# A change to a kernel

A Trainium2 kernel in raw Bass. Each change is traced through the code before it is run; then its result is given, and at the end why.

## The inputs

From the reference program:

~~~python
kernel_name = 'mk_pixart_seq_d4_seqx_r8_3ad432'
~~~

The reference program's inputs, by name, type and shape:

~~~text
x: float32 [128, 64, 128]
cond_1024: float32 [128, 128]
ctx_1024: float32 [128, 64, 128]
mask_BxS2_bf0: bool [128, 64]
L0_xcond_ln_gamma: float32 [128]
L0_xcond_ln_beta: float32 [128]
L0_xcond_Wq: float32 [128, 128]
L0_xcond_Wk: float32 [128, 128]
L0_xcond_Wv: float32 [128, 128]
L0_xcond_router_W: float32 [384, 3]
L0_xcond_router_b: float32 [3]
L0_xcond_e_w1: float32 [3, 384, 256]
L0_xcond_e_b1: float32 [3, 256]
L0_xcond_e_w2: float32 [3, 256, 128]
L0_xcond_e_b2: float32 [3, 128]
L0_xcond_gate_w1: float32 [384, 128]
L0_xcond_gate_b1: float32 [128]
L0_xcond_gate_w2: float32 [128, 128]
L0_xcond_gate_b2: float32 [128]
L0_xcond_out_w: float32 [128, 128]
L0_xcond_out_b: float32 [128]
L1_xcond_ada_w: float32 [128, 768]
L1_xcond_ada_b: float32 [768]
L1_xcond_qkv_w: float32 [128, 384]
L1_xcond_qkv_b: float32 [384]
L1_xcond_sa_proj_w: float32 [128, 128]
L1_xcond_sa_proj_b: float32 [128]
L1_xcond_q_w: float32 [128, 128]
L1_xcond_q_b: float32 [128]
L1_xcond_kv_w: float32 [128, 256]
L1_xcond_kv_b: float32 [256]
L1_xcond_ca_proj_w: float32 [128, 128]
L1_xcond_ca_proj_b: float32 [128]
L1_xcond_fc1_w: float32 [128, 512]
L1_xcond_fc1_b: float32 [512]
L1_xcond_fc2_w: float32 [512, 128]
L1_xcond_fc2_b: float32 [128]
L2_xcond_W_mod: float32 [128, 768]
L2_xcond_b_mod: float32 [768]
L2_xcond_W_qkv: float32 [128, 384]
L2_xcond_b_qkv: float32 [384]
L2_xcond_W_proj: float32 [128, 128]
L2_xcond_b_proj: float32 [128]
L2_xcond_W_qc: float32 [128, 128]
L2_xcond_b_qc: float32 [128]
L2_xcond_W_kvc: float32 [128, 256]
L2_xcond_b_kvc: float32 [256]
L2_xcond_W_cproj: float32 [128, 128]
L2_xcond_b_cproj: float32 [128]
L2_xcond_W_mlp1: float32 [128, 512]
L2_xcond_b_mlp1: float32 [512]
L2_xcond_W_mlp2: float32 [512, 128]
L2_xcond_b_mlp2: float32 [128]
L3_xcond_ln1_w: float32 [256, 128]
L3_xcond_ln1_b: float32 [256]
L3_xcond_ln2_w: float32 [256, 128]
L3_xcond_ln2_b: float32 [256]
L3_xcond_ln3_w: float32 [256, 128]
L3_xcond_ln3_b: float32 [256]
L3_xcond_qkv_w: float32 [384, 128]
L3_xcond_sa_out_w: float32 [128, 128]
L3_xcond_q_w: float32 [128, 128]
L3_xcond_k_w: float32 [128, 128]
L3_xcond_v_w: float32 [128, 128]
L3_xcond_ca_out_w: float32 [128, 128]
L3_xcond_ffn_w1: float32 [512, 128]
L3_xcond_ffn_b1: float32 [512]
L3_xcond_ffn_w2: float32 [128, 512]
L3_xcond_ffn_b2: float32 [128]
~~~

## The kernel

This version passes the check below. Parts that the changes do not touch are left out, as marked.

~~~python
from contextlib import ExitStack
import concourse.bass as bass
import numpy as np
from concourse import mybir
F32 = mybir.dt.float32
U8 = mybir.dt.uint8
ALU = mybir.AluOpType
ACT = mybir.ActivationFunctionType
AX_X = mybir.AxisListType.X
D = 128
S = 64
B = 128
GB = 4
T = GB * S
NG = B // GB
# ... lines 16 to 21 stand in the diff
HOP, PE_HOP, LEAD = 0.07, 0.22, 30.0
EXP_TABLE, SILU_TABLE, GELU_TABLE, TANH_TABLE = range(4)
TT = T // 128
NH = 16
HD = D // NH
RG = 4
JH = NH // RG
HP = NH // 2
PV = 2 * HD
FC = 4
NE = 3
# ... lines 33 to 40 stand in the diff
for _name, _n in [("L0_xcond_ln_gamma", 1), ("L0_xcond_ln_beta", 1), ("L0_xcond_e_b1", 6), ("L0_xcond_e_b2", 3),
                  ("L0_xcond_gate_b1", 1), ("L0_xcond_gate_b2", 1), ("L0_xcond_out_b", 1),
# ... lines 43 to 50 left out
K_ID, K_CEN, K_AVG, K_MASK, K_COS, K_SIN, K_EPS, K_ONE = 0, 128, 256, 384, 388, 452, 516, 518
# ... lines 52 to 71 left out
class Steps:
    def __init__(self, known):
        self.known = known
        self.found, self.count, self.sem = {}, {}, {}
    def start(self, sems):
        self.sem = sems
        self.count = {e: 0 for e in sems}
    def tick(self, engine, *names):
        self.count[engine] += 1
        for n in names:
            assert n not in self.found, n
            self.found[n] = (engine, self.count[engine])
        return self.sem[engine], 1
    def done(self, *name):
# ... lines 86 to 97 stand in the diff
        bank_free, holder = [0.0] * BANKS, [None] * BANKS
        table = EXP_TABLE
        ready, waiting, next_of, left = [], {}, {}, {}
        for p in pieces:
            waiting[p.name] = len(p.after)
            for a in p.after:
                next_of.setdefault(a, []).append(p)
# ... lines 105 to 111 stand in the diff
            for p in ready:
# ... lines 113 to 126 left out
            (start, _), p, banks = best
# ... lines 128 to 134 stand in the diff
            at = 0
# ... lines 136 to 154 left out
        left, out = list(range(BANKS)), []
        for _, n in takes:
# ... lines 157 to 163 left out
def build(nc, io, known):
    st = Steps(known)
    tick, done = st.tick, st.done
    with ExitStack() as ctx:
        def sb(name, shape, dt=F32):
            return ctx.enter_context(nc.sbuf_tensor(name, shape, dt))
        def sem(name):
            return ctx.enter_context(nc.semaphore(name))
        pair = [ctx.enter_context(nc.psum_tensor(f"pair{i}", [128, 1024], F32)) for i in range(BANKS // 2)]
# ... lines 173 to 179 stand in the diff
        w0e2 = sb("w0e2", [128, NE, 2, D])
        w0g1, w0g2, w0o = sb("w0g1", [128, 3, D]), sb("w0g2", [128, D]), sb("w0o", [128, D])
        w1 = {n: sb("w1" + n, [128, k, D]) for n, k in (("qkv", 3), ("proj", 1), ("q", 1), ("kv", 2), ("cproj", 1), ("fc1", 4), ("fc2", 4))}
        w2 = {n: sb("w2" + n, [128, k, D]) for n, k in (("qkv", 3), ("proj", 1), ("q", 1), ("kv", 2), ("cproj", 1), ("fc1", 4), ("fc2", 4))}
        w3 = {n: sb("w3" + n, [128, k, D]) for n, k in (("qkv", 3), ("proj", 1), ("q", 1), ("kv", 2), ("cproj", 1), ("fc1", 4), ("fc2", 4), ("rot", 4))}
        table = sb("table", [128, NM, B])
        mask8 = sb("mask8", [128, B // 2, S], U8)
        buffers = {}
        class Group:
            def __init__(self, n):
                self.n, self.stream = n, n % NS
                def own(name, shape, dt=F32):
                    key = f"{name}{self.stream}"
                    if key not in buffers:
                        buffers[key] = sb(key, shape, dt)
# ... lines 195 to 201 stand in the diff
                self.rot, self.oT = own("rot", [128, T]), own("oT", [128, T])
# ... lines 203 to 207 left out
                halves = self.wide[:].rearrange("p c t -> p (c t)").rearrange("p (a n) -> p a n", a=2)
# ... lines 209 to 219 stand in the diff
        G0, G1 = groups[0:2]
# ... lines 221 to 223 left out
        ident = konst[:, K_ID:K_ID + 128]
        center = konst[:, K_CEN:K_CEN + 128]
        average = konst[:, K_AVG:K_AVG + 128]
        def col(name, i=0):
# ... lines 228 to 252 stand in the diff
            if len(v.shape) == 2:
                v = v.rearrange("e r -> (e r)")
            return cols[:, a:a + n], v.rearrange("(n p) -> p n", p=128)
        def chunks_in(t, name, rows=1):
            v = io[name]
            dst = t[:, :, :] if len(t.shape) == 3 else t[:, :]
# ... lines 259 to 261 left out
        straight = [
# ... lines 263 to 268 left out
            (w0e2[:].rearrange("p e c n -> p (e c) n"), io["L0_xcond_e_w2"].rearrange("e (c p) h -> p (e c) h", p=128)),
# ... lines 270 to 276 stand in the diff
            chunks_in(w1["fc1"], "L1_xcond_fc1_w"), chunks_in(w1["fc2"], "L1_xcond_fc2_w", 4),
# ... lines 278 to 282 left out
        turned = [("L3_xcond_ln1_w", "mod", 0, 2), ("L3_xcond_ln2_w", "mod", 2, 2), ("L3_xcond_ln3_w", "mod", 4, 2),
# ... lines 284 to 287 left out
        stage = G0.wide[:].rearrange("p c t -> p (c t)")[:, 0:len(blocks) * D].rearrange("p (c n) -> p c n", n=D)
# ... lines 289 to 295 left out
        for b2 in range(2):
# ... lines 297 to 300 left out
        condT, silT = G0.qT[:, 0:B], G0.kT[:, 0:B]
        tables = ([(M1 + i, w1["mod"][:, i, :], silT, col("L1_xcond_ada_b", i), i in (1, 4)) for i in range(6)]
                  + [(M2 + i, w2["mod"][:, i, :], silT, col("L2_xcond_b_mod", i), i in (1, 4)) for i in range(6)]
# ... lines 304 to 314 stand in the diff
            def _(sp):
                with nc.allow_non_contiguous_dma("weights in their layouts"):
                    for dst, src in straight:
                        sp.dma_start(dst, src).then_inc(loaded, 16)
                    for G in groups:
# ... lines 320 to 342 stand in the diff
                    for dst, src in vectors:
                        act.dma_start(dst, src).then_inc(loaded, 16)
# ... lines 345 to 368 stand in the diff
                    src = w3[w][:, i, :].rearrange("p (h t d) -> p h t d", h=NH, t=2)
                    dst = w3["rot"][:, n, :].rearrange("p (h t d) -> p h t d", h=NH, t=2)
                    dve.tensor_scalar(dst[:, :, 0, :], src[:, :, 1, :], -1.0, None, ALU.mult)
                    dve.tensor_copy(dst[:, :, 1, :], src[:, :, 0, :])
# ... lines 373 to 382 stand in the diff
        def claim(pe, name):
            for other in plan.before[name]:
                pe.wait_ge(*done("free", other))
            return tile(name)
        def tile(name):
            return bank[plan.where[name]]
# ... lines 389 to 460 left out
        def act_tables(act, number):
            act.add_instruction(mybir.InstLoadActFuncSet(name=nc.get_next_instruction_name(), act_func_set_id=number, ins=[], outs=[]))
        def act_out(act, G, name, dst, bias, *names, func=ACT.Identity):
            act.wait_ge(*done("mm", (G.n, *name)))
            act.activation(dst, tile((G.n, *name))[0:dst.shape[0], 0:T], func, bias=bias)\
                .then_inc(*tick("act", ("free", (G.n, *name)), *names))
# ... lines 467 to 557 left out
        def dve_residual(dve, G, name, bias, gate, end):
            name, x = (G.n, *name), G.x
            dve.wait_ge(*done("mm", name))
            if gate is None and bias is None:
                dve.tensor_tensor(x[:], tile(name)[:, 0:T], x[:], ALU.add).then_inc(*tick("dve", ("free", name), ("x", G.n, end)))
            elif gate is None:
                dve.scalar_tensor_tensor(x[:], tile(name)[:, 0:T], bias, x[:], ALU.add, ALU.add)\
                    .then_inc(*tick("dve", ("free", name), ("x", G.n, end)))
            else:
                dve.scalar_tensor_tensor(seqs(G.tmp[:, 3, :]), seqs(tile(name)[:, 0:T]), bias, gate, ALU.add, ALU.mult)\
# ... lines 568 to 583 stand in the diff
            dve.scalar_tensor_tensor(G.xn[:], tile(cen)[:, 0:T], col("L0_xcond_ln_gamma"), G.rstd[:], ALU.mult, ALU.mult)\
                .then_inc(*tick("dve", ("free", cen), ("xn 1", G.n, "0")))
# ... lines 586 to 597 stand in the diff
            wide = lambda ap: ap.unsqueeze(2).broadcast_to((128, GB // 2, S))
            p0 = G.ss[:, 0, 0:GB // 2 * S]
            return pairs, wide, p0, *(G.mx[:, 0, r, 0:GB // 2] for r in range(3))
        def dve_sub0(dve, G):
            pairs, wide, p0, top, _, _ = softmax0(G)
# ... lines 603 to 616 left out
        def act_scores0(act, G):
            act.wait_ge(*done("sub", G.n, "0"))
            act.activation(G.ss[:, 0, 0:GB // 2 * S], G.ss[:, 0, 0:GB // 2 * S], ACT.Exp, scale=SCALE0).then_inc(*tick("act", ("exp", G.n, "0")))
        def pe_turn_probs0(pe, G):
            pe.wait_ge(*done("p", G.n, "0"))
            b = claim(pe, (G.n, "0", "pT"))
# ... lines 623 to 654 stand in the diff
            dve.tensor_reduce(total, three(G.small[:, 2, :]), AX_X, ALU.add).then_inc(*tick("dve", ("route sum", G.n)))
# ... lines 656 to 662 stand in the diff
            act.activation(three(G.small[:, 2, :]), three(G.small[:, 1, :]), ACT.Exp).then_inc(*tick("act", ("route exp", G.n)))
        hidden_order = (2 * NE, *range(2 * NE))
        def pe_hidden0(pe, G, n):
            e, a = n // 2, n % 2 * D
            w = w0e1[:, e, :, a:a + D] if n < 2 * NE else w0g1[:]
            pe.wait_ge(*done("ev", G.n))
            pe_product(pe, (G.n, "0", "h", n), [(w[:, 0, :], G.xn[:]), (w[:, 1, :], G.rot[:])])
        def dve_hidden0(dve, G, k):
            n = hidden_order[k]
            name = (G.n, "0", "h", n)
            if k == 0 and G.n >= NS:
                dve.wait_ge(stored[G.stream], 16 * (G.n // NS))
            dve.wait_ge(*done("mm", name))
            if k >= 3:
                dve.wait_ge(*done("h", G.n, "0", hidden_order[k - 3]))
            dve.tensor_tensor(seqs(G.tmp[:, k % 3, :]), seqs(tile(name)[:, 0:T]), per_seq(G, MA + n), ALU.add)\
                .then_inc(*tick("dve", ("free", name), ("h pre", G.n, n)))
# ... lines 680 to 687 left out
        def act_gate0(act, G):
            name = (G.n, "0", "g2")
            act.wait_ge(*done("mm", name))
            act.activation(G.sq[:], tile(name)[:, 0:T], ACT.Tanh, bias=col("L0_xcond_gate_b2"), scale=0.5)\
                .then_inc(*tick("act", ("free", name), ("tanh", G.n)))
# ... lines 693 to 705 stand in the diff
            pe_product(pe, (G.n, "0", "e", e), [(w0e2[:, e, h, :], G.hid[:, 2 * e + h, :]) for h in range(2)])
# ... lines 707 to 713 stand in the diff
            if e:
                dve.wait_ge(*done("routed", G.n, e - 1))
                dve.wait_ge(*done("expert", G.n, e))
                dve.tensor_tensor(G.kT[:], G.kT[:], G.tmp[:, 3, :], ALU.add).then_inc(*tick("dve", ("routed", G.n, e)))
# ... lines 718 to 727 stand in the diff
                    pe.wait_ge(*done(*w))
                pe_product(pe, (G.n, *tile_name), mats)
            put(G, name, "pe", cost, emit, *after, takes=[(tile_name, 1)])
        def norm(G, tag, before, ready, scale, shift, dst, eps, src):
            cen, var = (tag, "cen"), (tag, "var")
            put_product(G, "cen" + tag, cen, PE_MM, [(center, src[:])], before, wait=[ready])
# ... lines 734 to 765 left out
        def values(G, tag, L, cross, before, src, ready):
            w = weights[L]
            def emit(pe):
                pe.wait_ge(*done(*ready))
                pe_values(pe, G, tag, src, w["kv"][:, 1, :] if cross else w["qkv"][:, 2, :])
            put(G, "v" + tag, "pe", PE_MM + 0.06, emit, *before, takes=[((tag, "v"), 1)])
            put(G, "vb" + tag, "act", ACT_VALUES, lambda act: act_values(act, G, tag), "v" + tag, gives=[(tag, "v")])
        def attention(G, tag, masked, *also):
            put(G, "s" + tag, "pe", PE_SCORES, lambda pe: pe_scores(pe, G, tag), "qT" + tag, "km" + tag,
                takes=[((tag, "s", 0), 2), ((tag, "s", 1), 2)])
            for c in range(2):
                put(G, f"sub{c}" + tag, "dve", (3 if masked else 2) * DVE_1024, lambda dve, c=c: dve_scores(dve, G, tag, c, masked),
                    "s" + tag, *also, gives=[(tag, "s", c)])
                put(G, f"turn{c}" + tag, "pe", 8 * PE_TURN, lambda pe, c=c: pe_turn_probs(pe, G, tag, c), f"sub{c}" + tag, takes=[((tag, "pT", c), 2)])
                put(G, f"exp{c}" + tag, "act", ACT_1024, lambda act, c=c: act_exp(act, G, tag, c), f"turn{c}" + tag, gives=[(tag, "pT", c)], table=EXP_TABLE)
            put(G, "mix" + tag, "pe", PE_MIX, lambda pe: pe_mix(pe, G, tag), "exp0" + tag, "exp1" + tag, "vb" + tag, takes=[((tag, "o"), 1)])
            put(G, "rec" + tag, "act", ACT_256 + ACT_SBUF, lambda act: act_mix(act, G, tag), "mix" + tag, table=EXP_TABLE)
            put(G, "oT" + tag, "dve", DVE_256, lambda dve: dve_mix(dve, G, tag), "rec" + tag, gives=[(tag, "o")])
# ... lines 784 to 804 left out
        def put_block0(G):
            n = G.n
# ... lines 807 to 870 stand in the diff
                s, c, a, b, m = (f"{L}{k}" for k in "sxabm")
# ... lines 872 to 888 left out
                values(G, c, L, 1, ["mix" + s, ctx_piece], ctx_src, ctx_ready)
# ... lines 890 to 896 stand in the diff
                mlp(G, m, L, ACT.Gelu_apprx_tanh if L == 2 else ACT.Gelu, p + b1, p + b2, gm, f"{L}")
                if L == 1:
                    norm(G, "2c", "mix" + c, ("c", n), None, None, G.cn, 1, G.cT)
            def pe_out(pe):
                pe.wait_ge(*done("x", n, "3"))
                b = claim(pe, (n, "out"))
                for t in range(TT):
                    ins = pe.transpose(b[:, t * 128:(t + 1) * 128], G.x[:, t * 128:(t + 1) * 128], ident)
# ... lines 905 to 950 stand in the diff
    "L0_xcond_gate_w1", "L0_xcond_gate_w2", "L0_xcond_out_w", "L1_xcond_ada_w", "L1_xcond_qkv_w", "L1_xcond_sa_proj_w",
# ... lines 952 to 961 left out
    for _ in range(2):
        nc = bacc.Bacc("TRN2", target_bir_lowering=False, num_devices=1)
        io = {n: nc.dram_tensor(f"in_{n}_dram", a.shape, mybir.dt.from_np(a.dtype), kind="ExternalInput").ap()
              for n, a in arrays.items()}
# ... lines 966 to 969 left out
~~~

## The check

Each version is built for the chip and then run in the instruction-level simulator with its race detector on. The run must end, and the outputs must be finite and agree with the reference within bounds. A version can fail by a data race, a semaphore race, a deadlock, NaN or inf, wrong values, a read of memory that it has not written, or a refusal by the build. The simulator fills memory that was never written with NaN and refuses most reads of bytes that still belong to an earlier tile. The race detector takes semaphore waits and drains, with what follows from them, as order. Queue order serves between TensorE's matmuls and transposes, except in the row-tile case below; on another engine it does not order a compute instruction's write after an earlier compute instruction's read, whatever the distance. It also counts as data races, when nothing orders them, two engines on one PSUM bank and 32-partition quadrant, reads included; two matmuls from different row tiles of one tiling mode into one bank and quadrant; and two Pool instructions in which different Q7 cores both read or both write the same 16 partitions, the cores being counted from each operand's start partition. A wait on an engine's compute instruction covers its earlier compute instructions. Most reads of SBUF or PSUM bytes last written under another tensor's name are refused, padding included.

## Change 1, to the kernel above

~~~diff
--- before.py
+++ after.py
@@ -16,6 +16,7 @@
 NS = 4
 ROUNDS = 8
 GI = NS * ROUNDS
+assert GI == NG
 PE_MM, PE_TURN, PE_SCORES, PE_MIX = 0.44, 0.12, 1.05, 1.95
 ACT_256, ACT_BIAS, ACT_SBUF, ACT_1024, ACT_VALUES, ACT_TABLE = 0.36, 0.45, 0.42, 0.96, 1.2, 1.3
 DVE_256, DVE_PTR, DVE_1024, DVE_MASK, DVE_SMALL = 0.36, 0.42, 1.16, 1.24, 0.2
@@ -33,8 +34,8 @@
 BANKS = 8
 SCALE = float(HD) ** -0.5
 SCALE0 = float(D) ** -0.5
-M1, M2, M3, MA, MGATE, MROUTE = 0, 6, 12, 18, 24, 25
-NM = 26
+M1, M2, M3, MA, MGATE = 0, 6, 12, 18, 24
+NM = 25
 COLS = {}
 def _column(name, n):
     COLS[name] = (sum(k for _, k in COLS.values()), n)
@@ -86,12 +87,12 @@
         engine, value = self.known.get(name, ("pe", 1))
         return self.sem[engine], value
 class Piece:
-    def __init__(self, name, engine, cost, emit, after, takes, gives, table):
+    def __init__(self, name, engine, cost, emit, after, takes, gives, table, lag):
         self.name, self.engine, self.cost, self.emit = name, engine, cost, emit
-        self.after, self.takes, self.gives, self.table = after, takes, gives, table
+        self.after, self.takes, self.gives, self.table, self.lag = after, takes, gives, table, lag
 class Timetable:
     def __init__(self, pieces):
-        self.order = {e: [] for e in ("pe", "act", "dve")}
+        self.order = {e: [] for e in ("pe", "act", "dve", "sp")}
         self.where, self.before, self.begin = {}, {}, {}
         ends, starts = {}, {}
         free = {e: 0.0 for e in self.order}
@@ -105,7 +106,7 @@
             if not p.after:
                 ready.append(p)
         for p in reversed(pieces):
-            left[p.name] = p.cost + HOP + max([left[q.name] for q in next_of.get(p.name, ()) if q.name[0] == p.name[0]], default=0.0)
+            left[p.name] = p.cost + p.lag + HOP + max([left[q.name] for q in next_of.get(p.name, ()) if q.name[0] == p.name[0]], default=0.0)
         rank = {p.name: p.name[0] * LEAD - left[p.name] for p in pieces}
         while ready:
             best = None
@@ -128,7 +129,7 @@
             ready.remove(p)
             if p.table is not None:
                 table = p.table
-            ends[p.name] = p.engine, start + p.cost
+            ends[p.name] = p.engine, start + p.cost + p.lag
             self.begin[p.name] = start
             free[p.engine] = start + p.cost
             self.order[p.engine].append(p)
@@ -173,7 +174,8 @@
         bank = [pair[i // 2][:, i % 2 * 512:i % 2 * 512 + 512] for i in range(BANKS)]
         konst = sb("konst", [128, NK])
         cols = sb("cols", [128, NCOL])
-        rbias, rbias3 = sb("rbias", [4, 1]), sb("rbias3", [NE, 1])
+        rbias, route_seq = sb("rbias", [128, NE]), sb("route_seq", [128, 4])
+        route_tok = sb("route_tok", [128, NG * TT, 4])
         w0q, w0k, w0v = sb("w0q", [128, D]), sb("w0k", [128, D]), sb("w0v", [128, D])
         w0r = sb("w0r", [128, 3, 4])
         w0e1 = sb("w0e1", [128, NE, 3, 2 * D])
@@ -195,7 +197,8 @@
                     return buffers[key]
                 self.rows = own("rows", [128, 2, TT, D])
                 self.x, self.cT = own("x", [128, T]), own("cT", [128, T])
-                self.mod = own("mod", [128, NM, GB])
+                self.pd = own("pd", [128, TT, 128])
+                self.pr = own("pr", [TT * NE, 128])
                 self.pen = own("pen", [128, GB // 2, S])
                 self.xn = own("xn", [128, T])
                 self.qT, self.kT, self.km = own("qT", [128, T]), own("kT", [128, T]), own("km", [128, JH, T])
@@ -209,11 +212,9 @@
                 self.ss = halves[:, 0, :].rearrange("q (r n) -> q r n", r=RG)
                 self.pT = halves[:, 1, :].rearrange("k (p h q) -> k p h q", p=2, q=128)
                 self.hid = self.wide[:, 0:6, :]
-                self.v0 = self.wide[0:S, 6:8, :].rearrange("k c t -> k (c t)")
                 self.tmp = self.wide[:, 8:12, :]
                 self.sq, self.rstd = self.wide[:, 12, :], self.wide[:, 13, :]
                 self.prob = self.km[:, 0:NE, :]
-                self.lg = self.wide[0:4, 14, :]
                 self.cn = self.rot
         visits = [Group(n) for n in range(GI)]
         groups = visits[0:NS]
@@ -228,25 +229,30 @@
             a, _ = COLS[name]
             return cols[:, a + i:a + i + 1]
         def per_seq(G, i):
-            return G.mod[:, i, :].unsqueeze(2).broadcast_to((128, GB, S))
+            return table[:, i, G.n * GB:(G.n + 1) * GB].unsqueeze(2).broadcast_to((128, GB, S))
         def seqs(ap):
             return ap.rearrange("p (b s) -> p b s", b=GB)
         pe_done, act_done = sem("pe_steps_done"), sem("act_steps_done")
         dve_done = sem("dve_steps_done")
         stored = [sem(f"group_stored_{n}") for n in range(NS)]
         rows_loaded = [sem(f"next_rows_loaded_{n}") for n in range(NS)]
+        probs_out = [sem(f"probs_written_{n}") for n in range(NS)]
+        probs_in = [sem(f"probs_spread_{n}") for n in range(NS)]
         sems = {"pe": pe_done, "act": act_done, "dve": dve_done}
         loaded = sem("weights_loaded")
         first_in = sem("first_group_loaded")
-        nums = [s.num for s in (*sems.values(), *stored, *rows_loaded)]
+        route_out, route_in = sem("route_table_written"), sem("route_table_spread")
+        nums = [s.num for s in (*sems.values(), *stored, *rows_loaded, *probs_out, *probs_in)]
         assert sorted(nums) == list(range(min(nums), max(nums) + 1))
         counters = range(min(nums), max(nums) + 1)
+        route_dram = nc.dram_tensor("route_by_parity", (2, B // 2, 4), F32).ap()
+        probs_dram = [nc.dram_tensor(f"probs_by_expert_{n}", (NE, TT, 128), F32).ap() for n in range(NS)]
         x_rows = io["x"].rearrange("b s d -> (b s) d")
         c_rows = io["ctx_1024"].rearrange("b s d -> (b s) d")
         out_rows = io["out"].rearrange("b s d -> (b s) d")
         def load_group(eng, G, first_row, signal):
             for n, rows in enumerate((x_rows, c_rows)):
-                eng.dma_start(G.rows[:, n], rows[bass.ds(first_row, T), :].rearrange("(t p) d -> p t d", p=128)).then_inc(signal, 16)
+                eng.dma_start(G.rows[:, n], rows[first_row:first_row + T, :].rearrange("(t p) d -> p t d", p=128)).then_inc(signal, 16)
         def vector_in(name):
             a, n = COLS[name]
             v = io[name]
@@ -270,7 +276,7 @@
             (w0g1[:], io["L0_xcond_gate_w1"].rearrange("(c p) h -> p c h", p=128)),
             chunks_in(w0g2, "L0_xcond_gate_w2"), chunks_in(w0o, "L0_xcond_out_w"),
             (w0r[:, :, 0:3], io["L0_xcond_router_W"].rearrange("(c p) e -> p c e", p=128)),
-            (rbias3[:], io["L0_xcond_router_b"].rearrange("(e o) -> e o", o=1)),
+            (rbias[:], io["L0_xcond_router_b"].rearrange("(o e) -> o e", o=1).broadcast_to((128, NE))),
             chunks_in(w1["mod"], "L1_xcond_ada_w"), chunks_in(w1["qkv"], "L1_xcond_qkv_w"),
             chunks_in(w1["proj"], "L1_xcond_sa_proj_w"), chunks_in(w1["q"], "L1_xcond_q_w"),
             chunks_in(w1["kv"], "L1_xcond_kv_w"), chunks_in(w1["cproj"], "L1_xcond_ca_proj_w"),
@@ -304,11 +310,20 @@
                   + [(M3 + i, w3["mod"][:, i, :], condT, col(f"L3_xcond_ln{i // 2 + 1}_b", i % 2), i % 2 == 0) for i in range(6)]
                   + [(MA + 2 * e + h, w0e1[:, e, 2, h * D:(h + 1) * D], condT, col("L0_xcond_e_b1", 2 * e + h), False)
                      for e in range(NE) for h in range(2)]
-                  + [(MGATE, w0g1[:, 2, :], condT, col("L0_xcond_gate_b1"), False), (MROUTE, w0r[:, 2, :], condT, rbias[:], False)])
+                  + [(MGATE, w0g1[:, 2, :], condT, col("L0_xcond_gate_b1"), False)])
         passed = [(w["proj"], col(p + qkv, 2), col(p + b)) for w, p, qkv, b in (
             (w1, "L1_xcond_", "qkv_b", "sa_proj_b"), (w2, "L2_xcond_", "b_qkv", "b_proj"))]
         passed += [(w["cproj"], col(p + kv, 1), col(p + b)) for w, p, kv, b in (
             (w1, "L1_xcond_", "kv_b", "ca_proj_b"), (w2, "L2_xcond_", "b_kvc", "b_cproj"))]
+        fold = groups[2].wide[:].rearrange("p c t -> p (c t)").rearrange("p (c n) -> p c n", n=D)
+        turn_in = [w0q[:], w0k[:], w0v[:]] + [w0e2[:, e, c, :] for e in range(NE) for c in range(2)]
+        e_b2 = cols[:, COLS["L0_xcond_e_b2"][0]:COLS["L0_xcond_e_b2"][0] + NE]
+        folds = ([(w, None, fold[:, n, :], None) for n, w in enumerate(turn_in)]
+                 + [(fold[:, 1, :], fold[:, 0, :], w0k[:], None)]
+                 + [(fold[:, 2, :], w0e1[:, e, 1, :], w0e1[:, e, 1, :], None) for e in range(NE)]
+                 + [(fold[:, 2, :], w0g1[:, 1, :], w0g1[:, 1, :], None), (fold[:, 2, :], w0r[:, 1, :], w0r[:, 1, :], None)]
+                 + [(fold[:, 3 + 2 * e + c, :], w0o[:], w0e2[:, e, c, :], None) for e in range(NE) for c in range(2)]
+                 + [(w0o[:], e_b2, e_b2, col("L0_xcond_out_b"))])
         st.start(sems)
         with nc.Block() as block:
             @block.sync
@@ -320,23 +335,41 @@
                         load_group(sp, G, G.n * T, first_in)
                 sp.wait_ge(loaded, 16 * (n_sp + n_act))
                 sp.wait_ge(first_in, 32 * NS)
+                sp.wait_ge(*done("route seq"))
+                with nc.allow_non_contiguous_dma("router rows by sequence parity"):
+                    sp.dma_start(route_dram.rearrange("b p e -> p b e"), route_seq[:]).then_inc(route_out, 16)
+                sp.wait_ge(route_out, 16)
+                for b2 in range(2):
+                    sp.dma_start(route_tok[64 * b2:64 * b2 + 64], route_dram[b2:b2 + 1].broadcast_to((64, B // 2, 4))).then_inc(route_in, 16)
+                sp.wait_ge(route_in, 32)
+            def pe_fold(pe, n):
+                w, rhs, dst, _ = folds[n]
+                if n >= 3:
+                    pe.wait_ge(*done("folded", n - 3))
+                b = bank[4 + n % 3][:, 0:dst.shape[-1]]
+                ins = pe.transpose(b, w, ident) if rhs is None else pe.matmul(b, w, rhs, start=True, stop=True)
+                ins.then_inc(*tick("pe", ("fold product", n)))
             @block.tensor
             def _(pe):
                 pe.wait_ge(loaded, 16 * (n_sp + n_act))
+                pe.wait_ge(*done("router pad"))
                 pe.transpose(bank[7][:, 0:B], G0.x[:, 0:D], ident).then_inc(*tick("pe", ("cond",)))
                 for n, (w, i) in enumerate(blocks):
-                    if n >= 7:
-                        pe.wait_ge(*done("turned", n - 7))
-                    pe.transpose(bank[n % 7][:, 0:D], stage[:, n, :], ident).then_inc(*tick("pe", ("turn", n)))
+                    if n >= 4:
+                        pe.wait_ge(*done("turned", n - 4))
+                    pe.transpose(bank[n % 4][:, 0:D], stage[:, n, :], ident).then_inc(*tick("pe", ("turn", n)))
+                    if n < len(folds):
+                        pe_fold(pe, n)
                 pe.wait_ge(*done("silu cond"))
+                pe.matmul(bank[7][:, 16:20], condT, w0r[:, 2, :], start=True, stop=True)
                 for n, (w, v, _) in enumerate(passed):
                     ins = pe.matmul(bank[7][:, 2 * n:2 * n + 1], w[:, 0, :], v, start=True, stop=True)
                 ins.then_inc(*tick("pe", ("passed",)))
                 pe.wait_ge(*done("turned", len(blocks) - 1))
                 for n, (m, w, rhs, _, _) in enumerate(tables):
-                    if n >= 7:
-                        pe.wait_ge(*done("table", n - 7))
-                    pe.matmul(bank[n % 7][0:w.shape[-1], 0:B], w, rhs, start=True, stop=True).then_inc(*tick("pe", ("table product", n)))
+                    if n >= 4:
+                        pe.wait_ge(*done("table", n - 4))
+                    pe.matmul(bank[n % 4][0:w.shape[-1], 0:B], w, rhs, start=True, stop=True).then_inc(*tick("pe", ("table product", n)))
             @block.scalar
             def _(act):
                 with nc.allow_non_contiguous_dma("per-feature vectors"):
@@ -345,24 +378,24 @@
                 act.wait_ge(*done("condT"))
                 act.activation(silT, condT, ACT.Silu).then_inc(*tick("act", ("silu cond",)))
                 act.wait_ge(*done("silu cond"))
+                for n, (w, rhs, dst, bias) in enumerate(folds):
+                    act.wait_ge(*done("fold product", n))
+                    act.activation(dst, bank[4 + n % 3][:, 0:dst.shape[-1]], ACT.Identity, bias=0.0 if bias is None else bias)\
+                        .then_inc(*tick("act", ("folded", n)))
             @block.vector
             def _(dve):
                 for G in groups:
                     dve.memset(G.vb[:], 0.0)
-                dve.memset(w0r[:, :, 3:4], 0.0)
-                dve.memset(rbias[:], 0.0).then_inc(*tick("dve", ("rbias zero",)))
+                    dve.memset(G.pd[:], 0.0)
+                dve.memset(w0r[:, :, 3:4], 0.0).then_inc(*tick("dve", ("router pad",)))
                 dve.wait_ge(loaded, 16 * (n_sp + n_act))
                 dve.wait_ge(*done("cond"))
                 dve.tensor_copy(condT, bank[7][:, 0:B]).then_inc(*tick("dve", ("condT",)))
                 dve.wait_ge(*done("condT"))
-                dve.memset(table[:, MROUTE, :], 0.0).then_inc(*tick("dve", ("route zero",)))
-                dve.wait_ge(*done("route zero"))
-                dve.wait_ge(*done("rbias zero"))
-                dve.tensor_copy(rbias[0:NE, :], rbias3[:])
                 dve.tensor_scalar(col("L0_xcond_gate_b2"), col("L0_xcond_gate_b2"), 0.5, None, ALU.mult)
                 for n, (w, i) in enumerate(blocks):
                     dve.wait_ge(*done("turn", n))
-                    dve.tensor_copy(w3[w][:, i, :], bank[n % 7][:, 0:D]).then_inc(*tick("dve", ("turned", n)))
+                    dve.tensor_copy(w3[w][:, i, :], bank[n % 4][:, 0:D]).then_inc(*tick("dve", ("turned", n)))
                 dve.wait_ge(*done("turned", len(blocks) - 1))
                 half = HD // 2
                 for n, (w, i) in enumerate(rot_of):
@@ -373,10 +406,12 @@
                 dve.wait_ge(*done("passed"))
                 for n, (_, _, b) in enumerate(passed):
                     dve.tensor_tensor(b, b, bank[7][:, 2 * n:2 * n + 1], ALU.add)
+                dve.tensor_copy(route_seq[:, NE:4], bank[7][:, 16 + NE:20])
+                dve.tensor_tensor(route_seq[:, 0:NE], bank[7][:, 16:16 + NE], rbias[:], ALU.add).then_inc(*tick("dve", ("route seq",)))
                 for n, (m, w, rhs, b, one) in enumerate(tables):
                     dve.wait_ge(*done("table product", n))
                     rows = slice(0, w.shape[-1])
-                    dve.tensor_scalar(table[rows, m, :], bank[n % 7][rows, 0:B], b, 1.0 if one else 0.0, ALU.add, ALU.add)\
+                    dve.tensor_scalar(table[rows, m, :], bank[n % 4][rows, 0:B], b, 1.0 if one else 0.0, ALU.add, ALU.add)\
                         .then_inc(*tick("dve", ("table", n)))
         nc.all_engine_barrier(sems_to_clear=counters)
         st.start(sems)
@@ -568,16 +603,6 @@
                     .then_inc(*tick("dve", ("free", name), ("gated", G.n, end)))
                 dve.wait_ge(*done("gated", G.n, end))
                 dve.tensor_tensor(x[:], x[:], G.tmp[:, 3, :], ALU.add).then_inc(*tick("dve", ("x", G.n, end)))
-        def pe_values0(pe, G):
-            b = claim(pe, (G.n, "0", "v"))
-            for i in range(GB):
-                s = i * S
-                ins = pe.matmul(b[0:S, i * D:(i + 1) * D], G.cT[:, s:s + S], w0v[:], start=True, stop=True)
-            ins.then_inc(*tick("pe", ("mm", (G.n, "0", "v"))))
-        def act_values0(act, G):
-            name = (G.n, "0", "v")
-            act.wait_ge(*done("mm", name))
-            act.activation(G.v0, tile(name)[0:S, :], ACT.Copy).then_inc(*tick("act", ("free", name), ("v", G.n, 0)))
         def dve_norm0(dve, G):
             cen = (G.n, "0", "cen")
             dve.wait_ge(*done("rstd", G.n, "0"))
@@ -586,12 +611,12 @@
             dve.wait_ge(*done("xn 1", G.n, "0"))
             dve.tensor_scalar(G.xn[:], G.xn[:], col("L0_xcond_ln_beta"), None, ALU.add).then_inc(*tick("dve", ("xn", G.n, "0")))
         def pe_scores0(pe, G):
-            pe.wait_ge(*done("qT", G.n, "0"))
+            pe.wait_ge(*done("xn", G.n, "0"))
             pe.wait_ge(*done("kT", G.n, "0"))
             b = claim(pe, (G.n, "0", "s"))
             for q in range(GB):
                 ins = pe.matmul(b[64 * (q % 2):64 * (q % 2) + 64, (q // 2) * S:(q // 2 + 1) * S],
-                                G.qT[:, q * S:(q + 1) * S], G.kT[:, q * S:(q + 1) * S], start=True, stop=True)
+                                G.xn[:, q * S:(q + 1) * S], G.kT[:, q * S:(q + 1) * S], start=True, stop=True)
             ins.then_inc(*tick("pe", ("mm", (G.n, "0", "s"))))
         def softmax0(G):
             pairs = lambda ap: ap.rearrange("q (p k) -> q p k", k=S)
@@ -623,32 +648,40 @@
             for p in range(GB // 2):
                 ins = pe.transpose(b[0:S, p * 128:(p + 1) * 128], G.ss[:, 0, p * S:(p + 1) * S], ident)
             ins.then_inc(*tick("pe", ("mm", (G.n, "0", "pT"))))
+        def act_probs0(act, G):
+            name = (G.n, "0", "pT")
+            act.wait_ge(*done("mm", name))
+            src = tile(name)[0:S, 0:T].rearrange("k (p b q) -> k p b q", p=TT, b=2)
+            for b2 in range(2):
+                act.activation(G.pd[64 * b2:64 * b2 + 64, :, 64 * b2:64 * b2 + 64], src[:, :, b2, :], ACT.Copy)\
+                    .then_inc(*tick("act", *([("free", name), ("pd", G.n)] if b2 else [])))
         def pe_evidence(pe, G):
-            pe.wait_ge(*done("pT", G.n, "0"))
-            pe.wait_ge(*done("v", G.n, 0))
+            pe.wait_ge(*done("pd", G.n))
             b = claim(pe, (G.n, "0", "ev"))
-            for q in range(GB):
-                ins = pe.matmul(b[:, q * S:(q + 1) * S], G.v0[:, q * D:(q + 1) * D],
-                                G.oT[0:S, q * S:(q + 1) * S], start=True, stop=True)
+            for p in range(TT):
+                ins = pe.matmul(b[:, p * 128:(p + 1) * 128], G.rows[:, 1, p, :], G.pd[:, p, :], start=True, stop=True)
             ins.then_inc(*tick("pe", ("mm", (G.n, "0", "ev"))))
         def pe_route(pe, G):
-            pe.wait_ge(*done("lg", G.n))
-            b = claim(pe, (G.n, "0", "lgT"))
+            pe.wait_ge(*done("ev", G.n))
+            b = claim(pe, (G.n, "0", "lg"))
             for t in range(TT):
-                ins = pe.transpose(b[:, 4 * t:4 * t + 4], G.lg[:, t * 128:(t + 1) * 128], ident[0:4, 0:4])
-            ins.then_inc(*tick("pe", ("mm", (G.n, "0", "lgT"))))
+                for k, src in enumerate((G.xn, G.rot)):
+                    ins = pe.matmul(b[:, 4 * t:4 * t + 4], src[:, t * 128:(t + 1) * 128], w0r[:, k, :], start=(k == 0), stop=(k == 1))
+            ins.then_inc(*tick("pe", ("mm", (G.n, "0", "lg"))))
         def routes(G):
             three = lambda ap: ap.rearrange("t (n e) -> t n e", e=4)[:, :, 0:NE]
             wide3 = lambda ap: ap.unsqueeze(2).broadcast_to((128, TT, NE))
             return three, wide3, *(G.small[:, 0, i * TT:(i + 1) * TT] for i in range(3))
         def dve_route_sub(dve, G):
             three, wide3, top, _, _ = routes(G)
-            name = (G.n, "0", "lgT")
-            lgT = three(tile(name)[:, 0:4 * TT])
+            name, lg = (G.n, "0", "lg"), three(G.small[:, 1, :])
             dve.wait_ge(*done("mm", name))
-            dve.tensor_reduce(top, lgT, AX_X, ALU.max).then_inc(*tick("dve", ("route max", G.n)))
+            dve.tensor_tensor(lg, three(tile(name)[:, 0:4 * TT]), route_tok[:, G.n * TT:(G.n + 1) * TT, 0:NE], ALU.add)\
+                .then_inc(*tick("dve", ("free", name), ("lg", G.n)))
+            dve.wait_ge(*done("lg", G.n))
+            dve.tensor_reduce(top, lg, AX_X, ALU.max).then_inc(*tick("dve", ("route max", G.n)))
             dve.wait_ge(*done("route max", G.n))
-            dve.tensor_tensor(three(G.small[:, 1, :]), lgT, wide3(top), ALU.subtract).then_inc(*tick("dve", ("free", name), ("route sub", G.n)))
+            dve.tensor_tensor(lg, lg, wide3(top), ALU.subtract).then_inc(*tick("dve", ("route sub", G.n)))
         def dve_route(dve, G):
             three, wide3, _, total, rec = routes(G)
             dve.wait_ge(*done("route exp", G.n))
@@ -656,7 +689,23 @@
             dve.wait_ge(*done("route sum", G.n))
             dve.reciprocal(rec, total).then_inc(*tick("dve", ("route rec", G.n)))
             dve.wait_ge(*done("route rec", G.n))
-            dve.tensor_tensor(three(G.small[:, 5, :]), three(G.small[:, 2, :]), wide3(rec), ALU.mult).then_inc(*tick("dve", ("route", G.n)))
+            dve.tensor_tensor(G.small[:, 5, 0:TT * NE].rearrange("t (n e) -> t n e", e=NE), three(G.small[:, 2, :]), wide3(rec), ALU.mult)\
+                .then_inc(*tick("dve", ("route", G.n)))
+        def pe_turn_route(pe, G):
+            pe.wait_ge(*done("route", G.n))
+            b = claim(pe, (G.n, "0", "pr"))
+            pe.transpose(b[0:TT * NE, 0:128], G.small[:, 5, 0:TT * NE], ident).then_inc(*tick("pe", ("mm", (G.n, "0", "pr"))))
+        def act_turn_route(act, G):
+            name = (G.n, "0", "pr")
+            act.wait_ge(*done("mm", name))
+            act.activation(G.pr[:], tile(name)[0:TT * NE, 0:128], ACT.Copy).then_inc(*tick("act", ("free", name), ("pr", G.n)))
+        def sp_spread(sp, G):
+            k = G.n // NS + 1
+            sp.wait_ge(*done("pr", G.n))
+            sp.dma_start(probs_dram[G.stream].rearrange("e t q -> t e q"), G.pr[:]).then_inc(probs_out[G.stream], 16)
+            sp.wait_ge(probs_out[G.stream], 16 * k)
+            sp.dma_start(G.prob, probs_dram[G.stream].rearrange("e t q -> e (t q)").unsqueeze(0).broadcast_to((128, NE, T)))\
+                .then_inc(probs_in[G.stream], 16)
         def act_route(act, G):
             three = lambda ap: ap.rearrange("t (n e) -> t n e", e=4)[:, :, 0:NE]
             act.wait_ge(*done("route sub", G.n))
@@ -693,13 +742,6 @@
         def dve_gate0(dve, G):
             dve.wait_ge(*done("tanh", G.n))
             dve.tensor_scalar(G.sq[:], G.sq[:], 0.5, 0.5, ALU.mult, ALU.add).then_inc(*tick("dve", ("gate", G.n)))
-        def pe_spread0(pe, G, e):
-            pe.wait_ge(*done("route", G.n))
-            b = claim(pe, (G.n, "0", "pb", e))
-            for t in range(TT):
-                ins = pe.matmul(b[:, t * 128:(t + 1) * 128], G.small[:, 5, 4 * t + e:4 * t + e + 1].broadcast_to((128, 128)),
-                                ident, start=True, stop=True)
-            ins.then_inc(*tick("pe", ("mm", (G.n, "0", "pb", e))))
         def pe_expert0(pe, G, e):
             for h in range(2):
                 pe.wait_ge(*done("h", G.n, "0", 2 * e + h))
@@ -707,7 +749,7 @@
         def dve_expert0(dve, G, e):
             name = (G.n, "0", "e", e)
             dve.wait_ge(*done("mm", name))
-            dve.wait_ge(*done("pb", G.n, e))
+            dve.wait_ge(probs_in[G.stream], 16 * (G.n // NS + 1))
             dst = G.kT[:] if e == 0 else G.tmp[:, 3, :]
             dve.scalar_tensor_tensor(dst, tile(name)[:, 0:T], col("L0_xcond_e_b2", e), G.prob[:, e, :], ALU.add, ALU.mult)\
                 .then_inc(*tick("dve", ("free", name), ("routed", G.n, 0) if e == 0 else ("expert", G.n, e)))
@@ -718,10 +760,10 @@
                 dve.wait_ge(*done("routed", G.n, e))
         weights = {1: w1, 2: w2, 3: w3}
         pieces = []
-        def put(G, name, engine, cost, emit, *after, takes=(), gives=(), table=None):
+        def put(G, name, engine, cost, emit, *after, takes=(), gives=(), table=None, lag=0.0):
             full = lambda t: (G.n, *t)
             pieces.append(Piece((G.n, name), engine, cost, emit, [a if len(a) == 2 and isinstance(a, tuple) else (G.n, a) for a in after],
-                                [(full(t), n) for t, n in takes], [full(t) for t in gives], table))
+                                [(full(t), n) for t, n in takes], [full(t) for t in gives], table, lag))
         def put_product(G, name, tile_name, cost, mats, *after, wait=()):
             def emit(pe):
                 for w in wait:
@@ -807,64 +849,62 @@
             norm(G, "0", "x in", ("x", n, "in"), None, None, G.xn, 0, G.x)
             put_product(G, "k0", ("0", "k"), PE_MM, [(w0k[:], G.cT[:])], "c in", wait=[("c", n)])
             put(G, "kT0", "act", ACT_256, lambda act: act_out(act, G, ("0", "k"), G.kT[:], 0.0, ("kT", n, "0")), "k0", gives=[("0", "k")])
-            put(G, "v0", "pe", PE_MM + 0.06, lambda pe: pe_values0(pe, G), "k0", takes=[(("0", "v"), 1)])
-            put(G, "vb0", "act", 0.55, lambda act: act_values0(act, G), "v0", gives=[("0", "v")])
-            put_product(G, "q0", ("0", "q"), PE_MM, [(w0q[:], G.xn[:])], "xn0", wait=[("xn", n, "0")])
-            put(G, "qT0", "act", ACT_256, lambda act: act_out(act, G, ("0", "q"), G.qT[:], 0.0, ("qT", n, "0")), "q0", gives=[("0", "q")])
-            put(G, "s0", "pe", 0.45, lambda pe: pe_scores0(pe, G), "qT0", "kT0", takes=[(("0", "s"), 1)])
+            put(G, "s0", "pe", 0.45, lambda pe: pe_scores0(pe, G), "xn0", "kT0", takes=[(("0", "s"), 1)])
             put(G, "sub0", "dve", 0.5, lambda dve: dve_sub0(dve, G), "s0", gives=[("0", "s")])
             put(G, "exp0", "act", 0.3, lambda act: act_scores0(act, G), "sub0", table=EXP_TABLE)
             put(G, "probs0", "dve", 0.65, lambda dve: dve_probs0(dve, G), "exp0")
             put(G, "turn0", "pe", 0.25, lambda pe: pe_turn_probs0(pe, G), "probs0", takes=[(("0", "pT"), 1)])
-            put(G, "pT0", "act", ACT_256, lambda act: act_out(act, G, ("0", "pT"), G.oT[0:S, :], 0.0, ("pT", n, "0")), "turn0", gives=[("0", "pT")])
-            put(G, "evid0", "pe", 0.5, lambda pe: pe_evidence(pe, G), "pT0", "vb0", takes=[(("0", "ev"), 1)])
+            put(G, "pd0", "act", 0.55, lambda act: act_probs0(act, G), "turn0", gives=[("0", "pT")])
+            put(G, "evid0", "pe", PE_MM, lambda pe: pe_evidence(pe, G), "pd0", takes=[(("0", "ev"), 1)])
             put(G, "ev0", "act", ACT_256, lambda act: act_out(act, G, ("0", "ev"), G.rot[:], 0.0, ("ev", n)), "evid0", gives=[("0", "ev")])
-            put_product(G, "lg0", ("0", "lg"), 2 * PE_MM, [(w0r[:, 0, :], G.xn[:]), (w0r[:, 1, :], G.rot[:])], "ev0", wait=[("ev", n)])
-            def dve_logits(dve):
-                name = (n, "0", "lg")
-                dve.wait_ge(*done("mm", name))
-                dve.tensor_tensor(seqs(G.lg), seqs(tile(name)[0:4, 0:T]), per_seq(G, MROUTE)[0:4], ALU.add)\
-                    .then_inc(*tick("dve", ("free", name), ("lg", n)))
-            put(G, "lgs0", "dve", DVE_256, dve_logits, "lg0", "mod", gives=[("0", "lg")])
-            put(G, "lgT0", "pe", 0.15, lambda pe: pe_route(pe, G), "lgs0", takes=[(("0", "lgT"), 1)])
-            put(G, "rsub0", "dve", 2 * DVE_SMALL, lambda dve: dve_route_sub(dve, G), "lgT0", gives=[("0", "lgT")])
+            put(G, "lg0", "pe", 0.6, lambda pe: pe_route(pe, G), "ev0", takes=[(("0", "lg"), 1)])
+            put(G, "rsub0", "dve", 3 * DVE_SMALL, lambda dve: dve_route_sub(dve, G), "lg0", gives=[("0", "lg")])
             put(G, "rexp0", "act", 0.22, lambda act: act_route(act, G), "rsub0", table=EXP_TABLE)
             put(G, "route0", "dve", 3 * DVE_SMALL, lambda dve: dve_route(dve, G), "rexp0")
+            put(G, "tr0", "pe", 0.1, lambda pe: pe_turn_route(pe, G), "route0", takes=[(("0", "pr"), 1)])
+            put(G, "pr0", "act", 0.25, lambda act: act_turn_route(act, G), "tr0", gives=[("0", "pr")])
+            put(G, "spread0", "sp", 2.5, lambda sp: sp_spread(sp, G), "pr0", lag=2.3)
             for k, h in enumerate(hidden_order):
                 put(G, f"h{h}", "pe", 2 * PE_MM, lambda pe, h=h: pe_hidden0(pe, G, h), "ev0", takes=[(("0", "h", h), 1)])
-                put(G, f"pre{h}", "dve", DVE_256, lambda dve, k=k: dve_hidden0(dve, G, k), f"h{h}", "mod",
+                put(G, f"pre{h}", "dve", DVE_256, lambda dve, k=k: dve_hidden0(dve, G, k), f"h{h}",
                     *([f"silu{hidden_order[k - 3]}"] if k >= 3 else []), gives=[("0", "h", h)])
                 put(G, f"silu{h}", "act", ACT_SBUF, lambda act, k=k: act_hidden0(act, G, k), f"pre{h}", table=SILU_TABLE)
             put(G, "g0", "pe", PE_MM, lambda pe: pe_gate0(pe, G), f"silu{2 * NE}", takes=[(("0", "g2"), 1)])
             put(G, "tanh0", "act", ACT_BIAS, lambda act: act_gate0(act, G), "g0", gives=[("0", "g2")], table=SILU_TABLE)
             put(G, "gate0", "dve", 0.3, lambda dve: dve_gate0(dve, G), "tanh0")
             for e in range(NE):
-                put(G, f"b{e}", "pe", PE_MM + 0.06, lambda pe, e=e: pe_spread0(pe, G, e), "route0", takes=[(("0", "pb", e), 1)])
-                put(G, f"pb{e}", "act", ACT_256, lambda act, e=e: act_out(act, G, ("0", "pb", e), G.prob[:, e, :], 0.0, ("pb", n, e)),
-                    f"b{e}", gives=[("0", "pb", e)])
                 put(G, f"e{e}", "pe", 2 * PE_MM, lambda pe, e=e: pe_expert0(pe, G, e), f"silu{2 * e}", f"silu{2 * e + 1}", takes=[(("0", "e", e), 1)])
-                put(G, f"r{e}", "dve", DVE_PTR + (DVE_256 + HOP if e else 0), lambda dve, e=e: dve_expert0(dve, G, e), f"e{e}", f"pb{e}",
+                put(G, f"r{e}", "dve", DVE_PTR + (DVE_256 + HOP if e else 0), lambda dve, e=e: dve_expert0(dve, G, e), f"e{e}", "spread0",
                     *([f"r{e - 1}"] if e else []), gives=[("0", "e", e)])
-            put_product(G, "o0", ("0", "out"), PE_MM, [(w0o[:], G.kT[:])], f"r{NE - 1}", wait=[("routed", n, NE - 1)])
             def dve_out0(dve):
                 dve.wait_ge(*done("gate", n))
-                dve_residual(dve, G, ("0", "out"), col("L0_xcond_out_b"), seqs(G.sq[:]), "0")
-            put(G, "x0", "dve", DVE_PTR + DVE_256 + HOP, dve_out0, "o0", "gate0", gives=[("0", "out")])
+                dve.tensor_tensor(G.tmp[:, 3, :], G.kT[:], G.sq[:], ALU.mult).then_inc(*tick("dve", ("gated", n, "0")))
+                dve.wait_ge(*done("gated", n, "0"))
+                dve.tensor_tensor(G.x[:], G.x[:], G.tmp[:, 3, :], ALU.add).then_inc(*tick("dve", ("x", n, "0")))
+            put(G, "x0", "dve", 2 * DVE_256 + HOP, dve_out0, f"r{NE - 1}", "gate0")
         def put_visit(G):
             n = G.n
             def dve_in(dve):
-                g = i * GI + n
                 if n >= NS:
                     dve.wait_ge(*done("x", n - NS, "3"))
-                dve.tensor_copy(G.mod[:], table[:, :, bass.ds(g * GB, GB)]).then_inc(*tick("dve", ("mod", n)))
-                dve.tensor_scalar(G.pen[:], mask8[:, bass.ds(g * (GB // 2), GB // 2), :], -3e38, 1e10, ALU.mult, ALU.mult)\
+                dve.tensor_scalar(G.pen[:], mask8[:, n * (GB // 2):(n + 1) * (GB // 2), :], -3e38, 1e10, ALU.mult, ALU.mult)\
                     .then_inc(*tick("dve", ("pen", n)))
                 dve.wait_ge(*done("pen", n))
             free = [(n - NS, "out")] if n >= NS else []
+            def sp_load(sp):
+                sp.wait_ge(*done("mm", (n - NS, "0", "ev")))
+                load_group(sp, G, n * T, rows_loaded[G.stream])
+            def sp_store(sp):
+                sp.wait_ge(*done("rows", n))
+                sp.dma_start(out_rows[n * T:(n + 1) * T, :].rearrange("(t p) d -> p t d", p=128),
+                             G.tmp[:, 0, :].rearrange("p (t d) -> p t d", d=D)).then_inc(stored[G.stream], 16)
+            if n >= NS:
+                put(G, "load", "sp", 0.2, sp_load, (n - NS, "evid0"), lag=2.5)
+                free += ["load"]
             put(G, "in", "pe", 4 * PE_TURN, lambda pe: pe_turn_in(pe, G), *free, takes=[(("in", "x"), 1), (("in", "c"), 1)])
             put(G, "x in", "act", ACT_256, lambda act: act_out(act, G, ("in", "x"), G.x[:], 0.0, ("x", n, "in")), "in", gives=[("in", "x")])
             put(G, "c in", "act", ACT_256, lambda act: act_out(act, G, ("in", "c"), G.cT[:], 0.0, ("c", n)), "in", gives=[("in", "c")])
-            put(G, "mod", "dve", 0.6, dve_in, *([(n - NS, "x3")] if n >= NS else []))
+            put(G, "pen", "dve", 0.3, dve_in, *([(n - NS, "x3")] if n >= NS else []))
             put_block0(G)
             for L, p in ((1, "L1_xcond_"), (2, "L2_xcond_"), (3, "L3_xcond_")):
                 eps = 0 if L == 3 else 1
@@ -890,7 +930,7 @@
                 projection(G, s, w["proj"], bias("proj") if bias else None, ga)
                 norm(G, b, "x" + s, ("x", n, s), *nb, G.xn, eps, G.x)
                 queries(G, c, L, 1, "xn" + b, ("xn", n, b), bias("cq") if bias else 0.0)
-                attention(G, c, L == 1)
+                attention(G, c, L == 1, *(["pen"] if L == 1 else []))
                 projection(G, c, w["cproj"], bias("cproj") if bias else None, None)
                 norm(G, m, "x" + c, ("x", n, c), *nm, G.xn, eps, G.x)
                 b1, b2 = {1: ("fc1_b", "fc2_b"), 2: ("b_mlp1", "b_mlp2"), 3: ("ffn_b1", "ffn_b2")}[L]
@@ -905,46 +945,36 @@
                 ins.then_inc(*tick("pe", ("mm", (n, "out"))))
             put(G, "out", "pe", 2 * PE_TURN, pe_out, "x3", takes=[(("out",), 1)])
             put(G, "rows", "act", ACT_256, lambda act: act_out(act, G, ("out",), G.tmp[:, 0, :], 0.0, ("rows", n)), "out", gives=[("out",)])
-        with nc.Fori(0, NG // GI) as i:
-            for G in visits:
-                put_visit(G)
-            plan = Timetable(pieces)
-            with nc.Block() as block:
-                @block.sync
-                def _(sp):
-                    def load_next(G, group):
-                        sp.wait_ge(*done("mm", (G.n, "in", "c")))
-                        load_group(sp, G, group * T, rows_loaded[G.stream])
-                    for G in visits[0:NS]:
-                        load_next(G, i * GI + G.n + NS)
-                    for G in visits:
-                        sp.wait_ge(*done("rows", G.n))
-                        sp.dma_start(out_rows[bass.ds((i * GI + G.n) * T, T), :].rearrange("(t p) d -> p t d", p=128),
-                                     G.tmp[:, 0, :].rearrange("p (t d) -> p t d", d=D)).then_inc(stored[G.stream], 16)
-                        if G.n + NS < GI:
-                            load_next(visits[G.n + NS], (i * GI + G.n + 2 * NS) % NG)
-                    for n in range(NS):
-                        sp.wait_ge(stored[n], 16 * ROUNDS)
-                        sp.wait_ge(rows_loaded[n], 32 * ROUNDS)
-                @block.tensor
-                def _(pe):
-                    for piece in plan.order["pe"]:
-                        piece.emit(pe)
-                @block.scalar
-                def _(act):
-                    act_tables(act, 6)
-                    table = EXP_TABLE
-                    for piece in plan.order["act"]:
-                        if piece.table == EXP_TABLE != table:
-                            act_tables(act, 6)
-                        if piece.table is not None:
-                            table = piece.table
-                        piece.emit(act)
-                @block.vector
-                def _(dve):
-                    for piece in plan.order["dve"]:
-                        piece.emit(dve)
-            nc.all_engine_barrier(sems_to_clear=counters)
+            put(G, "store", "sp", 0.1, sp_store, "rows", lag=2.0)
+        for G in visits:
+            put_visit(G)
+        plan = Timetable(pieces)
+        with nc.Block() as block:
+            @block.sync
+            def _(sp):
+                for piece in plan.order["sp"]:
+                    piece.emit(sp)
+                for n in range(NS):
+                    sp.wait_ge(stored[n], 16 * ROUNDS)
+            @block.tensor
+            def _(pe):
+                for piece in plan.order["pe"]:
+                    piece.emit(pe)
+            @block.scalar
+            def _(act):
+                act_tables(act, 6)
+                table = EXP_TABLE
+                for piece in plan.order["act"]:
+                    if piece.table == EXP_TABLE != table:
+                        act_tables(act, 6)
+                    if piece.table is not None:
+                        table = piece.table
+                    piece.emit(act)
+            @block.vector
+            def _(dve):
+                for piece in plan.order["dve"]:
+                    piece.emit(dve)
+        nc.all_engine_barrier(sems_to_clear=counters)
     return st
 _INS = ["x", "cond_1024", "ctx_1024", "mask_BxS2_bf0"] + list(COLS) + [
     "L0_xcond_Wq", "L0_xcond_Wk", "L0_xcond_Wv", "L0_xcond_router_W", "L0_xcond_router_b", "L0_xcond_e_w1", "L0_xcond_e_w2",
~~~

### Trace

1. The hunks, in order.
- `assert GI == NG`: 4·8 = 32 = 128/4.
- `MROUTE` goes, `NM` becomes 25. `Piece` gains `lag`; the timetable gains an "sp" engine.
- `rbias` becomes [128,3]. New: `route_seq` [128,4], `route_tok` [128,64,4], per-stream `pd` [128,2,128] and `pr` [6,128]. `mod`, `v0` and `lg` go.
- `per_seq` reads `table` directly. New semaphores `probs_out`, `probs_in`, `route_out`, `route_in`; new DRAM scratch.
- Setup: 22 weight folds on banks 4 to 6; turns and tables move to banks 0 to 3; router rows go through bank 7 and DRAM.
- Block 0: scores from `xn`, evidence from `rows` and `pd`, token-major logits, probabilities spread by DMA, and no output product.
- The `Fori` goes; loads, spreads and stores become timetable pieces.

2. Fold algebra. Folds 0 to 8 transpose Wq, Wk, Wv and six w0e2 chunks. Fold 9 is `matmul(WkT, WqT)` = Wk·Wqᵀ, so kT = Wq·Wkᵀ·cT and xnᵀ·kT is the old score. Folds 10 to 14 give Wv·W for evidence rows, matching evidence taken from raw context. Folds 15 to 20 give w0e2·w0o. Fold 21 gives w0oᵀ·e_b2 + out_b; route weights sum to one, so out_b appears once. The values agree.

3. Fold ordering. Fold n waits `done("folded", n - 3)`: bank 4+n%3 is then drained. Fold 9 waits for 6, which covers 0 and 1; fold 15 waits for 12, which covers 3 to 8. In-place destinations are written only after `done("fold product", n)`. Does a transpose source get overwritten early? w0k is read by folds 1 and 9 and written after product 9.

4. Do 22 folds all get issued? The printed w3 entries total 16 chunks without mod and `rot`, plus six mod chunks: 22 blocks, so `n < len(folds)` covers 0 to 21. The full list of blocks is partly left out; the visible counts agree. ACT enters folds after `silu cond`, which needs only the early cond transpose, so no cycle forms.

5. Setup banks. Turns use n%4 with `done("turned", n - 4)`, tables likewise after the last turn. DVE reads 0 to 3, ACT reads 4 to 6. Bank 7 columns 16:20 are written after `silu cond`, which follows DVE's read of cond. Several start flags in bank 7 clear only written-bits, not data, as the Trainium skill's PSUM page states, and none of these products accumulates. The pad column of w0r is zeroed before PE's `done("router pad")`.

6. Router rows. `route_seq` partition is sequence 2p+b; the store walks `p b e`, 128·4 = 512 elements on both sides. Is a [64,2,4] against [128,4] shape refused? Nothing printed settles a shape rule for DMA; the element orders are equal and each SBUF side takes partitions from dim 0. SP waits route_out 16 before reading, then route_in 32. `route_tok[64*b2+s, pair]` with pair = 2n+t matches token s of sequence 4n+2t+b2.

7. Evidence. ACT copies k rows 0:64 into partitions 64·b2 and columns 64·b2; off-diagonal blocks come from `dve.memset(G.pd[:], 0.0)` before the barrier. `tick` without names for b2=0 still counts, and b2=1 carries the names. The product contracts 128 tokens of `rows[:, 1, p, :]`: correct per pair. `rows` must outlive this read: `sp_load` waits `("mm", (n - NS, "0", "ev"))`, so the reload comes after.

8. Routing. lg is [128,8] in PSUM, accumulated per t with start then stop. DVE adds route_tok, waits `lg`, reduces, waits, and subtracts in place at identical addresses. `small[:,5,0:6]` is (t e), its transpose gives pr rows t·3+e, and the store goes to `t e q`: 6·128 elements in the same order. Read back as e,(t q), this is token order.

9. Spread hazards. For visit 4, `pr` is rewritten after visit 0's DMA read: DVE waited probs_in 16, whose DMA was issued after SP waited probs_out 16. x then flows to `out`, `in` and `pr` of visit 4. The same chain orders the reuse of probs_dram and of `prob` in `km`: PE's layer 3 reads of km precede `out`, and a wait on PE covers them. The count for visit 28 is 16·8 = 128, reached by eight DMAs.

10. `x0` without the o0 product. It reads kT after only `gate`; is kT complete? The kept line `dve.wait_ge(*done("routed", G.n, e))` closes expert 2, so both kT and tmp[:,3] are settled. `gated` is waited before the x update. Later ACT writes of kT follow xn, hence this read.

11. SP order and hang. `load` follows evid0, `spread0` follows pr0, `store` follows rows. `dve_hidden0` waits `stored` without a piece dependency on the store. Could SP hold store(n-4) behind spread(n)? The store becomes ready before `in(n)` has run its whole attention; the choice is keyed on start first, then rank. The selection loop is partly left out, so this is likely rather than proven.

12. Loads: 28, seven per stream, each 32; round 7 needs 224. The PE wait itself is in a left-out line; the former `load_next` sequence fed visit n with the same total, 32·(n//4). SP finally waits stored 128 on each stream before the clearing barrier.

13. `pen`. Masked attention formerly came after `mod` through block 0; now "pen" is passed in `*also`, and `dve_in` waits both the previous x3 and its own `pen`. No printed piece still names "mod".

14. Space. Added: 4·(1024+512) + 1024 = 7168 bytes, plus small columns. Removed: 4·416 + 512 = 2176. Growth is near 5 KB a partition; the total cannot be formed from the printed lines.

15. Weighing. No certain fault was met. The riskiest new access is the DMA write of `G.prob` with its DRAM round trip, closed by `sp.wait_ge(probs_out[G.stream], 16 * k)` and DVE's probs_in wait. Residual risk lies in the unequal DMA shapes, space and SP order. The forecast is a pass.

Verdict before the run: it passes the check (chance of passing: 77 in 100).

### Result

The version passed the check.

## Why change 1 passed

A near version failed with a data race:

~~~text
PsumBankConflict: PSUM bank conflict (core 0): DVE READ(pair3) and the earlier PE WRITE(pair3) both use PSUM bank 7, partitions 0-31, and nothing orders them: the earlier instruction is PE instruction #50 and engine DVE is only synchronized with PE instructions through #49.
Prior Instruction I-203 :  PE Matmult wait:S[dve_steps_done]>=24 out=[dt.float32@pair3_set+528:[[1024, 128], [1, 4]]] in=[dt.float32@w0r_set+8:[[12, 128], [1, 4]], dt.float32@qT0_set:[[256, 128], [1, 128]]] start_tensor_calc=True stop_tensor_calc=True tile_size=(128, 128) tile_position=(0, 0)  update:S[pe_steps_done]++1
[cut]
~~~

From that version to this one:

~~~diff
--- before.py
+++ after.py
@@ -362,9 +362,9 @@
                         pe_fold(pe, n)
                 pe.wait_ge(*done("silu cond"))
+                pe.matmul(bank[7][:, 16:20], condT, w0r[:, 2, :], start=True, stop=True)
                 for n, (w, v, _) in enumerate(passed):
                     ins = pe.matmul(bank[7][:, 2 * n:2 * n + 1], w[:, 0, :], v, start=True, stop=True)
                 ins.then_inc(*tick("pe", ("passed",)))
                 pe.wait_ge(*done("turned", len(blocks) - 1))
-                pe.matmul(bank[7][:, 16:20], condT, w0r[:, 2, :], start=True, stop=True).then_inc(*tick("pe", ("route product",)))
                 for n, (m, w, rhs, _, _) in enumerate(tables):
                     if n >= 4:
@@ -407,5 +407,4 @@
                 for n, (_, _, b) in enumerate(passed):
                     dve.tensor_tensor(b, b, bank[7][:, 2 * n:2 * n + 1], ALU.add)
-                dve.wait_ge(*done("route product"))
                 dve.tensor_copy(route_seq[:, NE:4], bank[7][:, 16 + NE:20])
                 dve.tensor_tensor(route_seq[:, 0:NE], bank[7][:, 16:16 + NE], rbias[:], ALU.add).then_inc(*tick("dve", ("route seq",)))
~~~

Bank 7 could most easily have broken: the router product shares it with the four `passed` products, and DVE reads both. The rule, from the check and the Trainium skill's PSUM page, is that two engines may not touch one bank and quadrant unordered, even at disjoint columns.

Here `pe.matmul(bank[7][:, 16:20], condT, w0r[:, 2, :], ...)` stands before the loop over `passed`, whose last product increments `("passed",)`. A wait on an engine's compute instruction covers its earlier compute instructions, so `dve.wait_ge(*done("passed"))` covers the router product, and the next printed PE writes use banks 0 to 3.

In the near version the product came after that increment, with its own `("route product",)`. DVE passed the `passed` wait and read `bank[7][:, 2 * n:2 * n + 1]` before its `route product` wait. The message fits: 1 transpose, 22 turns, 22 folds and 4 products make #49, and the router product is #50. Its output `pair3_set+528` is bank 7, column 16, and its wait, 24, is `router pad`, `condT` and 22 `turned`. The message as cut does not print the DVE instruction, but the only DVE reads of bank 7 between its `passed` wait and its `route product` wait are the `passed` additions. The near version's late wait guarded its own columns, not the bank.

The trace in hindsight. Step 3 misstates one read: fold 9 reads `fold[:, 1, :]` and `fold[:, 0, :]`, and `w0k` is only its destination; among the folds only fold 1 reads `w0k`. Its conclusion, that no source is overwritten early, stands. On the cause, step 5 came nearest: it placed columns 16:20 after DVE's read of `cond`, but it did not test DVE's later reads of bank 7 against that product, nor name `done("passed")`, which decides. Step 15 put the risk in `G.prob` instead, so the real risk was closed only in part. Step 4 rested on a partly hidden list; the message's 24 and #49 confirm 22 blocks and 22 folds. Steps 11 and 12 rested on left-out selection and PE wait lines, step 14 on an unformed total. The pass settles, for the simulator and build, the open doubts about DMA shapes, space and SP order; a chip run is not run.

To carry over. When a product is added to a PSUM bank another engine already reads, check that a wait orders each of the reader's reads of that bank before or after the new write, whatever columns each uses.
